# Graph-attention kernel: split source load and digit extraction in the tables stage, per-edge logit add moved to TensorE, and the layer-norm tail regrouped and spread over two DMA queues

A Trainium2 kernel in raw Bass, reviewed for correctness before it was run.

## The reference

~~~python
import numpy as np
import jax
import jax.numpy as jnp
def _softmax(x, axis=-1):
    return jax.nn.softmax(x, axis=axis)
def _gelu(x):
    return jax.nn.gelu(x, approximate=True)
def _silu(x):
    return jax.nn.silu(x)
def _sigmoid(x):
    return jax.nn.sigmoid(x)
def _layernorm(x, axis=-1, eps=1e-05):
    m = jnp.mean(x, axis=axis, keepdims=True)
    v = jnp.var(x, axis=axis, keepdims=True)
    return (x - m) / jnp.sqrt(v + eps)
def _scatter_add(tgt, idx, src, axis=0):
    return tgt.at[idx].add(src)
def _segment_sum(src, seg, n):
    return jax.ops.segment_sum(src, seg, n)
kernel_name = 'mk_gnn_resnorm_d1_gnn_r8_e929a3'
def setup_inputs(seed: int=0):
    np.random.seed(seed)
    _w = jnp.asarray
    def _rec_inputs():
        import jax
        import jax.numpy as jnp
        _gk = jax.random.key(seed)
        x = -0.000202 + 1 * jax.random.normal(jax.random.fold_in(_gk, 1), (12500, 64), jnp.float32)
        _s = jax.random.randint(jax.random.fold_in(_gk, 2), (200000,), 0, 12500, jnp.int32)
        _d = jax.random.randint(jax.random.fold_in(_gk, 3), (200000,), 0, 12500, jnp.int32)
        _loop = jnp.arange(12500, dtype=jnp.int32)
        src = jnp.concatenate([_s, _d, _loop])
        dst = jnp.concatenate([_d, _s, _loop])
        _o = jnp.argsort(dst, stable=True)
        src = src[_o]
        dst = dst[_o]
        edge_attr_18 = 0.000175535 + 1.00015 * jax.random.normal(jax.random.fold_in(_gk, 11), (412500, 18), jnp.float32)
        return (x, src, dst, edge_attr_18)
    x, src, dst, edge_attr_18 = _rec_inputs()
    def _L0_gnn_setup():
        import jax, jax.numpy as jnp
        import numpy as np
        N = 12500
        E = 200000
        DIM = 64
        H = 4
        D = 8
        DH = D * H
        VD = DIM // H
        RPE_IN = 18
        key = jax.random.key(seed)
        ks = jax.random.split(key, 12)
        x = jax.random.normal(ks[0], (N, DIM), dtype=jnp.float32)
        edge_index = jax.random.randint(ks[1], (2, E), 0, N, dtype=jnp.int64)
        edge_attr = jax.random.normal(ks[2], (E, RPE_IN), dtype=jnp.float32)
        sc = lambda fan_in: 1.0 / np.sqrt(fan_in)
        qkv_w = jax.random.uniform(ks[3], (DIM, 2 * DH + DIM), jnp.float32, -sc(DIM), sc(DIM))
        qkv_b = jax.random.uniform(ks[4], (2 * DH + DIM,), jnp.float32, -sc(DIM), sc(DIM))
        k_rpe_w = jax.random.uniform(ks[5], (RPE_IN, DH), jnp.float32, -sc(RPE_IN), sc(RPE_IN))
        k_rpe_b = jax.random.uniform(ks[6], (DH,), jnp.float32, -sc(RPE_IN), sc(RPE_IN))
        q_rpe_w = jax.random.uniform(ks[7], (RPE_IN, DH), jnp.float32, -sc(RPE_IN), sc(RPE_IN))
        q_rpe_b = jax.random.uniform(ks[8], (DH,), jnp.float32, -sc(RPE_IN), sc(RPE_IN))
        v_rpe_w = jax.random.uniform(ks[9], (RPE_IN, DIM), jnp.float32, -sc(RPE_IN), sc(RPE_IN))
        v_rpe_b = jax.random.uniform(ks[10], (DIM,), jnp.float32, -sc(RPE_IN), sc(RPE_IN))
        return {'x': x, 'edge_index': edge_index, 'edge_attr': edge_attr, 'qkv_w': qkv_w, 'qkv_b': qkv_b, 'k_rpe_w': k_rpe_w, 'k_rpe_b': k_rpe_b, 'q_rpe_w': q_rpe_w, 'q_rpe_b': q_rpe_b, 'v_rpe_w': v_rpe_w, 'v_rpe_b': v_rpe_b}
    _L0_gnn_all = _L0_gnn_setup()
    _L0_gnn_in = {k: v for k, v in _L0_gnn_all.items() if k in ('qkv_w', 'qkv_b', 'k_rpe_w', 'k_rpe_b', 'q_rpe_w', 'q_rpe_b', 'v_rpe_w', 'v_rpe_b')}
    del _L0_gnn_all
    return {'x': x, 'src': src, 'dst': dst, 'edge_attr_18': edge_attr_18, 'L0_gnn_qkv_w': _L0_gnn_in['qkv_w'], 'L0_gnn_qkv_b': _L0_gnn_in['qkv_b'], 'L0_gnn_k_rpe_w': _L0_gnn_in['k_rpe_w'], 'L0_gnn_k_rpe_b': _L0_gnn_in['k_rpe_b'], 'L0_gnn_q_rpe_w': _L0_gnn_in['q_rpe_w'], 'L0_gnn_q_rpe_b': _L0_gnn_in['q_rpe_b'], 'L0_gnn_v_rpe_w': _L0_gnn_in['v_rpe_w'], 'L0_gnn_v_rpe_b': _L0_gnn_in['v_rpe_b']}
def reference(x, src, dst, edge_attr_18, L0_gnn_qkv_w, L0_gnn_qkv_b, L0_gnn_k_rpe_w, L0_gnn_k_rpe_b, L0_gnn_q_rpe_w, L0_gnn_q_rpe_b, L0_gnn_v_rpe_w, L0_gnn_v_rpe_b):
    import jax
    import jax.numpy as jnp
    def _L0_gnn_ref(x, edge_index, edge_attr, qkv_w, qkv_b, k_rpe_w, k_rpe_b, q_rpe_w, q_rpe_b, v_rpe_w, v_rpe_b):
        import jax, jax.numpy as jnp
        import numpy as np
        N = 12500
        E = 200000
        DIM = 64
        H = 4
        D = 8
        DH = D * H
        VD = DIM // H
        RPE_IN = 18
        n = x.shape[0]
        e = edge_index.shape[1]
        qkv = x @ qkv_w + qkv_b
        q = qkv[:, :DH].reshape(n, H, D)
        k = qkv[:, DH:2 * DH].reshape(n, H, D)
        v = qkv[:, 2 * DH:].reshape(n, H, VD)
        s = edge_index[0]
        t = edge_index[1]
        scale = jnp.float32(D) ** (-0.5)
        qe = q[s] * scale
        qe = qe + (edge_attr @ q_rpe_w + q_rpe_b).reshape(e, H, D)
        ke = k[t] + (edge_attr @ k_rpe_w + k_rpe_b).reshape(e, H, D)
        ve = v[t] + (edge_attr @ v_rpe_w + v_rpe_b).reshape(e, H, VD)
        compat = jnp.einsum('ehd,ehd->eh', qe, ke)
        m = jax.ops.segment_max(compat, s, num_segments=n)
        ex = jnp.exp(compat - m[s])
        den = jax.ops.segment_sum(ex, s, num_segments=n)
        attn = ex / (den[s] + 1e-16)
        msg = (ve * attn[..., None]).reshape(e, DIM)
        out = jax.ops.segment_sum(msg, s, num_segments=n)
        return out
    edge_index = jnp.stack([src, dst])
    x = _layernorm(x + _L0_gnn_ref(x, edge_index, edge_attr_18, L0_gnn_qkv_w, L0_gnn_qkv_b, L0_gnn_k_rpe_w, L0_gnn_k_rpe_b, L0_gnn_q_rpe_w, L0_gnn_q_rpe_b, L0_gnn_v_rpe_w, L0_gnn_v_rpe_b), axis=-1)
    return x
_drawn_inputs = setup_inputs
def setup_inputs(seed=0):
    import zlib
    import numpy as np
    out = dict(_drawn_inputs(seed))
    spreads = {}
    factors = {}
    for name, (base, spread) in spreads.items():
        noise = np.random.default_rng([zlib.crc32(name.encode()), seed]).standard_normal(out[name].shape)
        drawn = base * np.exp(spread * noise) if base else spread * noise
        out[name] = jnp.asarray(drawn.astype(out[name].dtype))
    for name, factor in factors.items():
        out[name] = (out[name] * factor).astype(out[name].dtype)
    return out
~~~

## The kernel before

This version passed the check below.

Parts that the change does not touch are left out, as marked.

~~~python
import math
from contextlib import ExitStack
import numpy as np
import concourse.bass as bass
from concourse import mybir
F32 = mybir.dt.float32
BF16 = mybir.dt.bfloat16
I16 = mybir.dt.int16
I32 = mybir.dt.int32
ALU = mybir.AluOpType
ACT = mybir.ActivationFunctionType
AX = mybir.AxisListType
P = 128
N, E = 12500, 412500
DIM, H, D = 64, 4, 8
DH, VD = H * D, DIM // H
ATTR = 18
NB = math.ceil(N / P)
NN = NB * P
CT = 4
CE = CT * P
NU = 8
NS = 4
NCH = math.ceil(E / (CE * NU)) * NU
EP = NCH * CE
NT = NCH * CT
KV = DH + DIM
REC = KV + H
K0, V0 = H, H + DH
ROW = 104
WP = 101
WG = NCH // WP
WIN = 32
K_ROWS = WIN + ATTR + 1
FEAT = KV + DH
BIG = 2.0 ** 100
S0 = 56
SP = 24
SUM = 4
RB = 4
GN = 14
SX = 16
RROWS = EP + S0 + SX
XG = 7
# ... lines 45 to 47 left out
def gnn_kernel(nc, x, xT, src_lin, src_tiles, dst_lin, dst_tiles, attr, qkv_w, qkv_b, k_rpe_w, k_rpe_b,
               q_rpe_w, q_rpe_b, v_rpe_w, v_rpe_b, out):
    id_dram = nc.dram_tensor("id_dram", (NCH, 3, CE), I16, kind="Internal").ap()
    win_dram = nc.dram_tensor("win_dram", (NCH,), I32, kind="Internal").ap()
    over_dram = nc.dram_tensor("over_dram", (NCH,), F32, kind="Internal").ap()
    kv_dram = nc.dram_tensor("kv_dram", (NN, KV), F32, kind="Internal").ap()
    rec_dram = nc.dram_tensor("rec_dram", (RROWS, ROW), F32, kind="Internal").ap()
    with ExitStack() as keep:
        def kept(name, shape, dt=F32):
            return keep.enter_context(nc.sbuf_tensor(name, shape, dt))
        T = dict(
# ... lines 59 to 73 left out
        T["lo_f"] = digits.enter_context(nc.sbuf_tensor("lo_f", [P, NT], F32))
        T["hi_f"] = digits.enter_context(nc.sbuf_tensor("hi_f", [P, NT], F32))
        T["src_f"] = digits.enter_context(nc.sbuf_tensor("src_f", [P, NT], F32))
# ... lines 77 to 82 left out
def tables_stage(nc, T, xT, src_lin, src_tiles, dst_lin, qkv_w, qkv_b, k_rpe_w, k_rpe_b,
# ... lines 84 to 87 left out
    base, deg, w_attr = (T[k] for k in ("base", "deg", "w_attr"))
    win_row, flag = T["win_row"], T["flag"]
    GT, PAIRS, NG = 16, 8, 2
    SIGNS = 6
    HPAIRS = (GT - SIGNS) // 2
    GROUPS = NT // GT
    NXG = NB // XG
    with ExitStack() as ctx:
        def sb(name, shape, dt=F32):
            return ctx.enter_context(nc.sbuf_tensor(name, shape, dt))
        def sem(name):
            return ctx.enter_context(nc.semaphore(name))
        iota_i = sb("iota_i", [P, P], I32)
# ... lines 101 to 130 left out
        ps_hist = ctx.enter_context(nc.psum_tensor("ps_hist", [P, 512], F32))
        ps_sign = ctx.enter_context(nc.psum_tensor("ps_sign", [P, 512], F32))
        ps_half = ctx.enter_context(nc.psum_tensor("ps_half", [P, 512], F32))
        ps_row = ctx.enter_context(nc.psum_tensor("ps_row", [P, 512], F32))
        ps_x = [ctx.enter_context(nc.psum_tensor(f"ps_x{i}", [P, 8, P], F32)) for i in range(2)]
        src_in, srcl_in, dst_in = sem("src_in"), sem("srcl_in"), sem("dst_in")
        w_zero, w_in, wq_in, x_ones = sem("w_zero"), sem("w_in"), sem("wq_in"), sem("x_ones")
        iotas, consts, diag = sem("iotas"), sem("consts"), sem("diag")
        steps = sem("steps")
        lo_made, lo_out = sem("lo_made"), sem("lo_out")
        loc_made, loc_out = sem("loc_made"), sem("loc_out")
        win_made, win_out, win_in, flag_made = sem("win_made"), sem("win_out"), sem("win_in"), sem("flag_made")
        narrowed, widened = sem("narrowed"), sem("widened")
        one_rows, tallied = sem("one_rows"), sem("tallied")
        half_made, half_copied, hi_signs = sem("half_made"), sem("half_copied"), sem("hi_signs")
        sums_made, rows_summed = sem("sums_made"), sem("rows_summed")
        tail_zero, tail_out = sem("tail_zero"), sem("tail_out")
        x_in = [sem(f"x_in{i}") for i in range(2)]
        x_done, q_read = sem("x_done"), sem("q_read")
        kv_made = sem("kv_made")
        kv_out = [sem(f"kv_out{i}") for i in range(2)]
        n_w = 6
        row_parts = ((0, WP // 32 * 32), (WP // 32 * 32, WP))
        block = ctx.enter_context(nc.Block())
        @block.sync
        def _(sp):
            sp.dma_start(src_i[:, :], src_tiles).then_inc(src_in, 16)
            sp.dma_start(w_qkv[0:DIM, :], qkv_w).then_inc(wq_in, 16)
            sp.dma_start(w_qkv[DIM:DIM + 1, :], row_of(qkv_b)).then_inc(wq_in, 16)
            sp.wait_ge(x_ones, 2)
            for i in range(2):
                sp.dma_start(xt[i][0:DIM, :], xT[:, i * XG * P:(i + 1) * XG * P]).then_inc(x_in[i], 16)
            for linear, rows, arrived in ((dst_lin, dst_l, dst_in), (src_lin, srcl_i, srcl_in)):
                linear = linear.rearrange("(p g e) -> p g e", p=WP, g=WG)
                for p0, p1 in row_parts:
                    sp.dma_start(rows[p0:p1, :, :], linear[p0:p1, :, :]).then_inc(arrived, 16)
            sp.wait_ge(w_zero, 1)
            for c, w, b in ((0, k_rpe_w, k_rpe_b), (DH, v_rpe_w, v_rpe_b), (KV, q_rpe_w, q_rpe_b)):
# ... lines 169 to 191 left out
            with sp.Fori(0, NXG // 2 - 1) as it:
                for i in range(2):
                    sp.wait_ge(x_done, 2 * it + i + 1)
                    sp.dma_start(xt[i][0:DIM, :], xT[:, bass.ds((2 * it + 2 + i) * XG * P, XG * P)]).then_inc(x_in[i], 16)
                    table_out(2 * it + i, i)
            for i in range(2):
# ... lines 198 to 206 left out
        def _(pool):
            pool.iota(iota_i[:, :], pattern=[[1, P]], base=0, channel_multiplier=0).then_inc(iotas, 1)
            pool.iota(iota_pi[:, :], pattern=[[0, 1]], base=0, channel_multiplier=1).then_inc(iotas, 1)
            pool.memset(ident[:, :], 0.0).then_inc(diag, 1)
            pool.memset(later[:, :], 1.0).then_inc(diag, 1)
            pool.wait_ge(diag, 2)
            pool.affine_select(out=ident[:, :], in_=ident[:, :], compare_op=ALU.not_equal, fill=1.0,
                               base=0, pattern=[[-1, P]], channel_multiplier=1).then_inc(diag, 1)
            pool.affine_select(out=later[:, :], in_=later[:, :], compare_op=ALU.is_gt, fill=0.0,
                               base=0, pattern=[[1, P]], channel_multiplier=-1).then_inc(diag, 1)
            pool.memset(tail[:, :], 0.0).then_inc(tail_zero, 1)
            pool.wait_ge(diag, 4)
        @block.vector
        def _(dve):
            n = 0
            def step(ins):
                nonlocal n
                n += 1
                ins.then_inc(steps, 1)
                dve.wait_ge(steps, n)
            dve.memset(xt[0][DIM:DIM + 1, :], 1.0).then_inc(x_ones, 1)
            dve.memset(xt[1][DIM:DIM + 1, :], 1.0).then_inc(x_ones, 1)
            dve.memset(w_attr[:, :], 0.0).then_inc(w_zero, 1)
            dve.memset(zeros[:, :], 0.0).then_inc(consts, 1)
            dve.memset(ones[:, :], 1.0).then_inc(consts, 1)
            dve.wait_ge(iotas, 2)
            dve.tensor_copy(iota_row[:, :], iota_i[:, :]).then_inc(consts, 1)
            dve.tensor_copy(iota_f[:, :], iota_i[:, :]).then_inc(consts, 1)
            dve.tensor_copy(iota_p[:, :], iota_pi[:, :]).then_inc(consts, 1)
            dve.wait_ge(consts, 5)
            dve.tensor_single_scalar(cols_half[:, :], iota_f[:, 0:NB + 1], -0.5, ALU.add).then_inc(half_made, 1)
            step(dve.tensor_copy(value[:, :, :], iota_row[:, :].unsqueeze(2).broadcast_to((P, P, 2))))
            dve.wait_ge(src_in, 16)
            step(dve.tensor_single_scalar(dig_i[:, :], src_i[:, :], P - 1, ALU.bitwise_and))
            dve.tensor_copy(lo_w[:, :], dig_i[:, :]).then_inc(narrowed, 1)
            dve.wait_ge(narrowed, 1)
            step(dve.tensor_single_scalar(dig_i[:, :], src_i[:, :], 7, ALU.arith_shift_right))
            dve.tensor_copy(hi_w[:, :], dig_i[:, :]).then_inc(narrowed, 1)
            dve.wait_ge(narrowed, 2)
            dve.tensor_copy(src_f[:, :], src_i[:, :]).then_inc(narrowed, 1)
            def one_hots(g, i):
                def tiles(t, pairs, n):
                    return t[:, bass.ds(GT * g, 2 * pairs)].rearrange("p (k a t) -> p k a t", a=1, t=2).broadcast_to((P, pairs, n, 2))
                dve.wait_ge(tallied, g + 1)
                dve.tensor_tensor(h_lo[i][:, :, :, :], value[:, :, :].unsqueeze(1).broadcast_to((P, PAIRS, P, 2)), tiles(lo_w, PAIRS, P),
                                  ALU.is_equal)
                dve.tensor_tensor(h_hi[i][:, :, :, :], value[:, 0:NB, :].unsqueeze(1).broadcast_to((P, HPAIRS, NB, 2)), tiles(hi_w, HPAIRS, NB),
                                  ALU.is_equal).then_inc(one_rows, 1)
            FIRST = 12
            with dve.Fori(0, FIRST // NG) as it:
                for i in range(NG):
                    one_hots(NG * it + i, i)
            dve.wait_ge(dst_in, 32)
            step(dve.tensor_reduce(win_f[:, :], dst_l[:, :, :], AX.X, ALU.min))
            step(dve.tensor_single_scalar(win_f[:, :], win_f[:, :], float(NN - WIN), ALU.min))
            step(dve.tensor_reduce(over[:, :], dst_l[:, :, :], AX.X, ALU.max))
# ... lines 263 to 280 left out
            for g in range(GROUPS - NG, GROUPS):
                one_hots(g, g % NG)
            dve.wait_ge(tallied, NG + GROUPS)
            step(dve.tensor_copy(signs[:, :], ps_sign[:, 0:NB + 1]))
            step(dve.tensor_sub(signs[:, 0:NB], signs[:, 0:NB], signs[:, 1:NB + 1]))
# ... lines 286 to 291 left out
            step(dve.tensor_copy(row_base[:, :], ps_row[:, 0:1]))
            step(dve.tensor_sub(incl[:, NB - 1:NB], incl[:, NB - 1:NB], deg[:, NB - 1:NB]))
            step(dve.tensor_scalar(base[:, :], incl[:, :], row_base[:, 0:1], None, ALU.add))
            dve.wait_ge(loc_made, WG)
            dve.wait_ge(flag_made, 1)
            dve.wait_ge(lo_made, 2)
            dve.wait_ge(narrowed, 3)
        @block.tensor
        def _(pe):
            pe.sem_inc(tallied, NG)
            pe.wait_ge(consts, 5)
            for ps in (ps_hist, ps_sign):
                nc.tensor.matmul(ps[:, 0:NB + 1], zeros[:, :], zeros[:, 0:NB + 1], start=True, stop=False,
                                 skip_group_check=True)
            def tally(g, i):
                pe.wait_ge(one_rows, g + 1)
                for k in range(GT - SIGNS):
                    nc.tensor.matmul(ps_hist[:, 0:NB], h_lo[i][:, k // 2, :, k % 2], h_hi[i][:, k // 2, :, k % 2],
                                     start=False, stop=False, skip_group_check=True)
                pe.wait_ge(hi_signs, g + 1)
                for k in range(GT - SIGNS, GT):
                    last = nc.tensor.matmul(ps_sign[:, 0:NB + 1], h_lo[i][:, k // 2, :, k % 2], s_hi[i][:, k - (GT - SIGNS), :],
                                            start=False, stop=False, skip_group_check=True)
                last.then_inc(tallied, 1)
            pe.wait_ge(wq_in, 32)
            with pe.Fori(0, NXG // 2) as it:
                for i in range(2):
                    for b in range(XG):
                        tally(2 * XG * it + XG * i + b, (XG * i + b) % NG)
                        if b == 0:
                            pe.wait_ge(x_in[i], 16 * it + 16)
                            pe.wait_ge(q_read, 2 * it + i + 1)
                        last = nc.tensor.matmul(ps_x[i][:, b, :], xt[i][:, b * P:(b + 1) * P], w_qkv[:, :],
                                                start=True, stop=True)
                    last.then_inc(x_done, 1)
            with pe.Fori(NB // NG, GROUPS // NG) as it:
                for i in range(NG):
                    tally(NG * it + i, i)
            pe.wait_ge(sums_made, 1)
            pe.wait_ge(diag, 4)
            nc.tensor.matmul(ps_row[:, 0:1], later[:, :], incl[:, NB - 1:NB], start=True,
                             stop=True).then_inc(rows_summed, 1)
        @block.scalar
        def _(act):
            act.sem_inc(q_read, 2)
            for i in range(2):
                act.sem_inc(kv_out[i], 16)
            act.wait_ge(narrowed, 2)
            act.activation(lo_f[:, :], lo_w[:, :], ACT.Copy).then_inc(widened, 1)
            act.activation(hi_f[:, :], hi_w[:, :], ACT.Copy).then_inc(widened, 1)
            act.wait_ge(half_made, 1)
            act.activation(ps_half[:, 0:NB + 1], cols_half[:, :], ACT.Copy).then_inc(half_copied, 1)
            act.wait_ge(half_copied, 1)
            act.wait_ge(widened, 2)
            def higher(g, i):
                act.wait_ge(tallied, g + 1)
                for k in range(SIGNS):
                    last = act.activation(s_hi[i][:, k, :], ps_half[:, 0:NB + 1], ACT.Sign, scale=-1.0,
                                          bias=hi_f[:, bass.ds(GT * g + GT - SIGNS + k, 1)])
                last.then_inc(hi_signs, 1)
            def tables(xg, i, turn):
                act.wait_ge(x_done, xg + 1)
                act.wait_ge(kv_out[i], 16 * turn + 16)
                act.activation(kvt[i][:, :, :], ps_x[i][:, 0:XG, DH:DH + KV], ACT.Copy).then_inc(kv_made, 1)
                act.activation(q_tab[:, bass.ds(xg * XG, XG), :], ps_x[i][:, 0:XG, 0:DH], ACT.Copy,
                               scale=float(D) ** -0.5).then_inc(q_read, 1)
            def groups_of(xg, i, turn, before):
                for b in range(XG):
                    higher(XG * xg + b, (XG * i + b) % NG)
                    if b == 1 and before:
                        tables(xg - 1, (i - 1) % 2, turn + (i - 1) // 2)
            groups_of(0, 0, 0, False)
            with act.Fori(0, NXG // 2 - 1) as it:
                groups_of(2 * it + 1, 1, it, True)
                groups_of(2 * it + 2, 0, it + 1, True)
            groups_of(NXG - 1, 1, NXG // 2 - 1, True)
            with act.Fori(NB // NG, NB // NG + 1) as it:
                for i in range(NG):
                    higher(NG * it + i, i)
# ... lines 371 to 374 left out
def sort_stage(nc, T, x, attr, dst_tiles, id_dram, kv_dram, rec_dram):
# ... lines 376 to 378 left out
    with ExitStack() as ctx:
        def sb(name, shape, dt=F32):
            return ctx.enter_context(nc.sbuf_tensor(name, shape, dt))
        def sem(name):
            return ctx.enter_context(nc.semaphore(name))
# ... lines 384 to 395 left out
        more_dram = nc.dram_tensor("more_dram", (NB,), I32, kind="Internal").ap()
# ... lines 397 to 409 left out
        def pb(name, shape):
            return ctx.enter_context(nc.psum_tensor(name, shape, F32))
        ps_const = ctx.enter_context(nc.psum_tensor("ps_const", [P, 8, P], BF16))
# ... lines 413 to 428 left out
        LOADS = {False: 16 * 3, True: 16 * 2}
        HEAD = 2 * NU
        def steps(eng, step, head=True):
            for u in range(HEAD if head else 0):
                step(u, u % NU, u // NU)
# ... lines 434 to 461 left out
        def send_loop(pool, general):
# ... lines 463 to 482 left out
            LAG = 4
# ... lines 484 to 488 left out
        def vector_loop(dve, general):
# ... lines 490 to 517 left out
            def place(u, j):
                dve.wait_ge(kv_copied, u + 1)
                dve.wait_ge(placed, u + 1)
                dve.wait_ge(ranked, u + 1)
                dve.tensor_tensor(place_i[j][:, :], first[j][:, :], rank[j][:, :], ALU.add).then_inc(filled, 1)
                dve.tensor_tensor(qk[j % NS][:, :, :], recs[j][:, :, REC:REC + DH], recs[j][:, :, K0:V0], ALU.mult).then_inc(dotted, 1)
            def total(u, j):
                dve.wait_ge(dotted, u + 1)
                dve.tensor_reduce(recs[j][:, :, 0:H], qk[j % NS][:, :, :].rearrange("p j (h d) -> p j h d", h=H),
# ... lines 527 to 609 left out
        def scalar_loop(act, general):
            def records(u, j, turn):
                act.wait_ge(feats, u + 1)
                if not starts(u, NU):
                    act.wait_ge(scattered[j], 16 * CT * turn)
                act.activation(recs[j][:, :, K0:REC + DH], ps_feat[j % 2][:, :, :], ACT.Copy).then_inc(kv_copied, 1)
            def offsets(u, j, turn):
                act.wait_ge(loaded[j], LOADS[general] * turn + LOADS[general])
                if not starts(u, NS):
                    act.wait_ge(looked, u - NS + 1)
                act.activation(lo_hotT[j % NS][:, :], ids_b[j][:, 0, :], ACT.Abs, bias=minus_p[:, 0:1]).then_inc(lo_off, 1)
                if not general:
                    act.activation(edge_in[j][0:WIN, :], ids_b[j][0:WIN, 2, :], ACT.Abs, bias=minus_p[0:WIN, 0:1]).then_inc(dst_off, 1)
            def turned(u, j):
                act.wait_ge(lo_off, u + 1)
                act.activation(lo_hotT[j % NS][:, :], lo_hotT[j % NS][:, :], ACT.Relu, scale=-1.0, bias=one[:, 0:1]).then_inc(lo_hotT_made, 1)
                if not general:
                    act.wait_ge(dst_off, u + 1)
                    act.activation(edge_in[j][0:WIN, :], edge_in[j][0:WIN, :], ACT.Relu, scale=-1.0,
                                   bias=one[0:WIN, 0:1]).then_inc(dst_hotT_made, 1)
            def step(u, j, turn):
                ahead, ahead_turn = slot(j, turn, -2)
# ... lines 632 to 634 left out
                act.wait_ge(counted, u + 1)
                act.activation(free_rec[(j + 1) % 2][:, :], ps_cnt[:, 0:NB], ACT.Copy).then_inc(table_ready, 1)
                if soon:
                    records(u, j, turn)
# ... lines 639 to 648 left out
            records(NCH - 1, (NCH - 1) % NU, NCH // NU - 1)
        def both_ways(eng, loop):
            general = eng.value_load(flag[0:1, 0:1], min_val=0, max_val=1)
            with eng.If(general < 1):
# ... lines 653 to 674 left out
        def _(dve):
# ... lines 676 to 678 left out
            dve.memset(one[:, :], 1.0).then_inc(biases, 1)
            dve.tensor_copy(ident_b[:, :], ident[:, :]).then_inc(const_in, 1)
            dve.memset(ones_b[:, :], 1.0).then_inc(const_in, 1)
            dve.tensor_copy(number_b[:, :], iota_p[:, :].broadcast_to((P, P))).then_inc(const_in, 1)
# ... lines 683 to 686 left out
            dve.wait_ge(more_steps, 1)
            dve.tensor_scalar(most[:, :], most[:, :], float(SX - 1 - S0), 0.0, ALU.add, ALU.max).then_inc(more_steps, 1)
            dve.wait_ge(more_steps, 2)
            dve.tensor_copy(more_i[:, :], most[:, :]).then_inc(more_steps, 1)
            dve.wait_ge(more_steps, 3)
            dve.tensor_single_scalar(more_i[:, :], more_i[:, :], int(math.log2(SX)), ALU.arith_shift_right).then_inc(more_made, 1)
            both_ways(dve, vector_loop)
        @block.tensor
        def _(pe):
            nc.tensor.matmul(ps_cnt[:, 0:NB], ident[:, :], base[:, :], start=True, stop=False, skip_group_check=True)
            nc.tensor.transpose(ps_look[1][0:NB, 0, :], deg[:, :], ident[:, :]).then_inc(deg_up, 1)
            pe.wait_ge(const_in, 4)
            for k, turned in enumerate((number_b,) + (ones_b,) * (CT - 1) + (later_b,)):
                last = nc.tensor.transpose(ps_const[:, k, :], turned[:, :], ident_b[:, :])
# ... lines 701 to 703 left out
        def _(act):
            act.activation(free_rec[0][:, :], base[:, :], ACT.Copy).then_inc(table_ready, 1)
            act.wait_ge(biases, 2)
            both_ways(act, scalar_loop)
def attend_stage(nc, T, rec_dram, out):
    iota_f, ident, q_tab, base, deg, y, more = (T[k] for k in ("iota_f", "ident", "q_tab", "base", "deg", "y", "more"))
    with ExitStack() as ctx:
        def sb(name, shape, dt=F32):
            return ctx.enter_context(nc.sbuf_tensor(name, shape, dt))
        def sem(name):
            return ctx.enter_context(nc.semaphore(name))
        def pb(name, shape):
            return ctx.enter_context(nc.psum_tensor(name, shape, F32))
# ... lines 717 to 752 left out
            sem(n) for n in ("start_made", "idx_made", "q_up", "qk_made", "dotted_all", "past_made", "known_made", "with_known",
                             "topped", "expd", "dve_spent", "summed"))
        whole, den_safe, den_inv, scaled, added, cut_made = (
            sem(n) for n in ("whole", "den_safe", "den_inv", "scaled", "added", "cut_made"))
        prob_copied, pool_spent = sem("prob_copied"), sem("pool_spent")
        xi_made, xr_in, x_maxed, x_expd, x_steps = (sem(n) for n in ("xi_made", "xr_in", "x_maxed", "x_expd", "x_steps"))
        gathers = sem("gathers")
        MORE = 16
        SH = (S0 - SP) // 2
        def steps(eng, step):
            for b in range(2):
                step(b, b, 0)
            with eng.Fori(0, (NB - 2 - RB) // RB) as it:
                for j in range(RB):
                    step(RB * it + 2 + j, 2 + j, it)
            for b in range(NB - RB, NB):
                step(b, b % RB, b // RB)
        def is_last(b, n):
            return isinstance(b, int) and b >= NB - n
        def is_first(b, n):
            return isinstance(b, int) and b < n
        def by_head(t):
            return t.rearrange("p (h d) -> p h d", h=H)
        def further(eng, b, passes, one):
            m = eng.value_load(more[0:1, bass.ds(b, 1)], min_val=0, max_val=EP)
            with eng.If(m > 0):
                with eng.Fori(0, m):
                    one(eng.snap(passes))
                    eng.reg_add(passes, passes, 1)
        def count(eng, name):
            passes = eng.alloc_register(name)
            eng.reg_mov(passes, 0)
            return passes
        block = ctx.enter_context(nc.Block())
        @block.sync
        def _(sp):
            full = N // P
            for g in range(NB // GN):
                sp.wait_ge(normed, g + 1)
                b0, b1 = g * GN, min((g + 1) * GN, full)
                sp.dma_start(out[b0 * P:b1 * P, :].rearrange("(b p) f -> p b f", p=P), y[:, b0:b1, :]).then_inc(y_out, 16)
            sp.dma_start(out[full * P:N, :], y[0:N - full * P, full, :]).then_inc(y_out, 16)
            sp.wait_ge(y_out, 16 * (NB // GN + 1))
        @block.gpsimd
        def _(pool):
            def gather(r, b):
                pool.tensor_copy(idx[r][:, :], start_i[:, bass.ds(b, 1)]).then_inc(idx_made, 1)
                pool.wait_ge(idx_made, b + 1)
# ... lines 801 to 803 left out
            def edge_part(r, b, turn):
                i = r % 2
                if not is_first(b, 2):
                    pool.wait_ge(with_known, b - 1)
                pool.wait_ge(rec_in[r], 16 * turn + 16)
                pool.wait_ge(past_made, b + 1)
                pool.tensor_tensor(known[i][:, :, :].rearrange("p h s -> p s h"), rec[r][:, :, 0:H],
                                   past[i][:, :].unsqueeze(2).broadcast_to((P, S0, H)), ALU.subtract).then_inc(known_made, 1)
            def add_on(b, j):
                r, i = j % RB, j % 2
# ... lines 814 to 818 left out
                pool.wait_ge(scaled, b + 1)
                pool.tensor_tensor(row, acc[i][:, :], row, ALU.add).then_inc(added, 1)
            def step(b, j, turn):
                r, i = j % RB, j % 2
                pool.wait_ge(prob_copied, b + 1)
                if not is_first(b, 2):
                    pool.wait_ge(summed, b - 1)
                products_of_values(pool, rec[r], prob_s[i][:, :, :], msg[i], S0 - SP, S0).then_inc(pool_spent, 1)
                if not is_last(b, 2):
                    edge_part((j + 2) % RB, b + 2, turn + (j + 2) // RB)
# ... lines 829 to 847 left out
            steps(pool, step)
            for b in range(NB - 2, NB):
                further(pool, b, passes, gather_more)
                add_on(b, b)
        @block.tensor
        def _(pe):
            def step(b, j, turn):
                i = j % 2
                pe.wait_ge(dve_spent, b + 1)
                pe.wait_ge(pool_spent, b + 1)
                for k in range(0, S0, SUM):
                    last = nc.tensor.matmul(ps_sum[i][:, 0:SUM, :], ident[:, :], msg[i][:, k:k + SUM, :], start=(k == 0),
                                            stop=(k + SUM == S0))
                last.then_inc(summed, 1)
            steps(pe, step)
        @block.vector
        def _(dve):
            n = 0
            def end(ins):
                nonlocal n
                n += 1
                ins.then_inc(ends, 1)
                dve.wait_ge(ends, n)
            dve.memset(eps[:, :], 1e-5).then_inc(eps_set, 1)
            dve.memset(tiny[:, :], 1e-16).then_inc(eps_set, 1)
            dve.tensor_copy(start_i[:, :], base[:, :]).then_inc(start_made, 1)
            dve.tensor_scalar(cut[:, :], deg[:, :], -BIG, BIG, ALU.mult, ALU.add).then_inc(cut_made, 1)
            for i in range(2):
                end(dve.memset(ps_lg[i][:, :, S0:S0 + 1], -BIG / 2))
            end(dve.tensor_single_scalar(left[:, :], deg[:, :], -float(S0), ALU.add))
            end(dve.tensor_scalar(next_x[:, :], base[:, :], float(S0), float(EP), ALU.add, ALU.min))
            def logit_ops(b, j, turn):
                r, i = j % RB, j % 2
                lg = ps_lg[i][:, :, 0:S0]
                def dot():
                    dve.wait_ge(rec_in[r], 16 * turn + 16)
                    dve.wait_ge(q_up, b + 1)
                    dve.tensor_tensor(qk[i][:, :, :], rec[r][:, :, K0:V0], ps_q[i][:, 0:DH].unsqueeze(1).broadcast_to((P, S0, DH)),
                                      ALU.mult).then_inc(qk_made, 1)
                def total():
                    dve.wait_ge(qk_made, b + 1)
                    dve.tensor_reduce(lg.rearrange("p h s -> p s h"), qk[i][:, :, :].rearrange("p s (h d) -> p s h d", h=H), AX.X,
                                      ALU.add).then_inc(dotted_all, 1)
                def edge():
                    dve.wait_ge(dotted_all, b + 1)
                    dve.wait_ge(known_made, b + 1)
                    dve.tensor_tensor(lg, lg, known[i][:, :, :], ALU.add).then_inc(with_known, 1)
                def top():
                    dve.wait_ge(with_known, b + 1)
                    dve.tensor_reduce(neg[r][:, :], ps_lg[i][:, :, 0:S0 + 1], AX.X, ALU.max, negate=True).then_inc(topped, 1)
                return dot, total, edge, top
            def sum_ops(b, j):
                r, i = j % RB, j % 2
                def gather_sums():
                    dve.wait_ge(summed, b + 1)
                    dve.wait_ge(added, b + 1)
                    dve.tensor_reduce(acc[i][:, :], ps_sum[i][:, 0:SUM, :].rearrange("p s f -> p f s"), AX.X,
                                      ALU.add).then_inc(whole, 1)
                def more():
                    further(dve, b, passes, lambda done: one_more(b, r, i, done))
                def invert():
                    dve.wait_ge(den_safe, b + 1)
                    dve.reciprocal(den[r][:, :], den[r][:, :]).then_inc(den_inv, 1)
                return gather_sums, more, invert
            def one_more(b, r, i, done):
# ... lines 913 to 941 left out
                chain(dve.tensor_reduce(acc_x[:, :], msg_x[:, :, :].rearrange("p s f -> p f s"), AX.X, ALU.add))
                chain(dve.tensor_tensor(acc[i][:, :], acc[i][:, :], acc_x[:, :], ALU.add))
                assert kx == MORE, kx
            def step(b, j, turn):
                r, i = j % RB, j % 2
                nothing = lambda: None
                dot, total, edge, top = (nothing,) * 4 if is_last(b, 1) else logit_ops(b + 1, j + 1, turn + (j + 1) // RB)
                gather_sums, more, invert = (nothing,) * 3 if is_first(b, 2) else sum_ops(b - 2, j - 2)
                gather_sums()
                dot()
                more()
                dve.wait_ge(prob_copied, b + 1)
                products_of_values(dve, rec[r], ps_prob[i][:, :, 0:SH], msg[i], 0, SH)
                total()
                invert()
                products_of_values(dve, rec[r], ps_prob[i][:, :, SH:2 * SH], msg[i], SH, 2 * SH).then_inc(dve_spent, 1)
                edge()
                top()
            passes = count(dve, "dve_passes")
            for op in logit_ops(0, 0, 0):
                op()
            steps(dve, step)
            for b in range(NB - 2, NB):
                for op in sum_ops(b, b):
                    op()
            dve.wait_ge(added, NB + 2)
            dve.wait_ge(squared, NB)
            for g in range(NB // GN):
                rows = y[:, g * GN:(g + 1) * GN, :]
                dve.tensor_tensor(rows, rows, minus_mean[:, g * GN:(g + 1) * GN].unsqueeze(2).broadcast_to((P, GN, DIM)),
                                  ALU.add).then_inc(centred, 1)
            dve.wait_ge(rooted, 1)
            end(dve.reciprocal(rstd[:, :], rstd[:, :]))
            for g in range(NB // GN):
                rows = y[:, g * GN:(g + 1) * GN, :]
                dve.wait_ge(centred, g + 1)
                dve.tensor_tensor(rows, rows, rstd[:, g * GN:(g + 1) * GN].unsqueeze(2).broadcast_to((P, GN, DIM)),
                                  ALU.mult).then_inc(normed, 1)
        @block.scalar
        def _(act):
            def query(b, j):
                if not is_first(b, 2):
                    act.wait_ge(qk_made, b - 1)
                act.activation(ps_q[j % 2][:, 0:DH], q_tab[:, bass.ds(b, 1), :].rearrange("p a f -> p (a f)"), ACT.Copy).then_inc(q_up, 1)
            def mask(b, j):
                i = j % 2
                if not is_first(b, 2):
                    act.wait_ge(known_made, b - 1)
                act.activation(past[i][:, :], iota_f[:, 0:S0], ACT.Relu, scale=BIG, bias=cut[:, bass.ds(b, 1)]).then_inc(past_made, 1)
            def exps(p, logits, negated, total, done):
                for h in range(H):
                    last = act.activation(p[:, h, :], logits[:, h, :], ACT.Exp, bias=negated[:, h:h + 1],
                                          accum_out=total[:, h:h + 1])
                last.then_inc(done, 1)
            def softmax(b, j):
                act.wait_ge(topped, b + 1)
                exps(ps_prob[j % 2][:, :, 0:S0], ps_lg[j % 2][:, :, 0:S0], neg[j % RB], den[j % RB], expd)
                act.wait_ge(expd, b + 1)
                act.activation(den[j % RB][:, :], den[j % RB][:, :], ACT.Identity, bias=tiny[:, 0:1]).then_inc(den_safe, 1)
                if not is_first(b, 2):
                    act.wait_ge(pool_spent, b - 1)
                act.activation(prob_s[j % 2][:, :, :], ps_prob[j % 2][:, :, S0 - SP:S0], ACT.Copy).then_inc(prob_copied, 1)
            def one_more(done):
                act.wait_ge(x_maxed, done + 1)
# ... lines 1006 to 1017 left out
            def statistics(b):
                row = y[:, bass.ds(b, 1), :].rearrange("p a f -> p (a f)")
                act.wait_ge(added, b + 3)
                act.activation(spread_out[:, 0, :], row, ACT.Copy, scale=-1.0 / DIM,
                               accum_out=minus_mean[:, bass.ds(b, 1)]).then_inc(averaged, 1)
                act.wait_ge(averaged, b + 1)
                act.activation(spread_out[:, 1, :], row, ACT.Square, bias=minus_mean[:, bass.ds(b, 1)],
                               accum_out=rstd[:, bass.ds(b, 1)]).then_inc(squared, 1)
            act.wait_ge(cut_made, 1)
            for b in range(2):
                mask(b, b)
                query(b, b)
            passes = count(act, "act_passes")
            act.wait_ge(eps_set, 2)
            softmax(0, 0)
            steps(act, step)
            for b in range(NB - 2, NB):
                further(act, b, passes, one_more)
                statistics(b)
            act.wait_ge(eps_set, 2)
            act.wait_ge(squared, NB)
            act.activation(rstd[:, :], rstd[:, :], ACT.Sqrt, bias=eps[:, 0:1], scale=1.0 / DIM).then_inc(rooted, 1)
def products_of_values(eng, rec, prob, msg, s0, s1):
    return eng.tensor_tensor(
        msg[:, s0:s1, :].rearrange("p s (h d) -> p s h d", h=H),
        rec[:, s0:s1, V0:REC].rearrange("p s (h d) -> p s h d", h=H),
        prob.rearrange("p h s -> p s h").unsqueeze(3).broadcast_to((P, s1 - s0, H, VD)), ALU.mult)
def kernel(x, src, dst, edge_attr_18, L0_gnn_qkv_w, L0_gnn_qkv_b, L0_gnn_k_rpe_w, L0_gnn_k_rpe_b,
# ... lines 1046 to 1067 left out
    for name, a in arrays.items():
        a = np.ascontiguousarray(a)
        feed[f"in_{name}"] = a
        args.append(nc.dram_tensor(f"in_{name}", a.shape, mybir.dt.from_np(a.dtype), kind="ExternalInput").ap())
    args.append(nc.dram_tensor("out_y", (N, DIM), F32, kind="ExternalOutput").ap())
# ... lines 1073 to 1076 left out
~~~

## The change

The first histogram groups should start once a 112-column head of the source indices has landed, so the load, the digit extraction and the widening copy into `hi_f` are cut into a head and a rest, and the `src_f` conversion goes to GpSimd. In the attention stage the add of `known` onto the logits leaves VectorE: an identity matmul accumulates it into `ps_lg`, after an opening matmul has set the written-bits of those columns. At the end, six of the seven row groups are centred, rooted, scaled and stored ahead of the last group, with stores alternating between the SP and ACT queues.

~~~diff
--- before.py
+++ after.py
@@ -90,8 +90,9 @@
     GT, PAIRS, NG = 16, 8, 2
     SIGNS = 6
     HPAIRS = (GT - SIGNS) // 2
     GROUPS = NT // GT
+    HEAD = XG * GT
     NXG = NB // XG
     with ExitStack() as ctx:
         def sb(name, shape, dt=F32):
             return ctx.enter_context(nc.sbuf_tensor(name, shape, dt))
@@ -139,9 +140,9 @@
         steps = sem("steps")
         lo_made, lo_out = sem("lo_made"), sem("lo_out")
         loc_made, loc_out = sem("loc_made"), sem("loc_out")
         win_made, win_out, win_in, flag_made = sem("win_made"), sem("win_out"), sem("win_in"), sem("flag_made")
-        narrowed, widened = sem("narrowed"), sem("widened")
+        narrowed, widened, src_wide, src_first = sem("narrowed"), sem("widened"), sem("src_wide"), sem("src_first")
         one_rows, tallied = sem("one_rows"), sem("tallied")
         half_made, half_copied, hi_signs = sem("half_made"), sem("half_copied"), sem("hi_signs")
         sums_made, rows_summed = sem("sums_made"), sem("rows_summed")
         tail_zero, tail_out = sem("tail_zero"), sem("tail_out")
@@ -153,9 +154,10 @@
         row_parts = ((0, WP // 32 * 32), (WP // 32 * 32, WP))
         block = ctx.enter_context(nc.Block())
         @block.sync
         def _(sp):
-            sp.dma_start(src_i[:, :], src_tiles).then_inc(src_in, 16)
+            for c0, c1, arrived in ((0, HEAD, src_first), (HEAD, NT, src_in)):
+                sp.dma_start(src_i[:, c0:c1], src_tiles[:, c0:c1]).then_inc(arrived, 16)
             sp.dma_start(w_qkv[0:DIM, :], qkv_w).then_inc(wq_in, 16)
             sp.dma_start(w_qkv[DIM:DIM + 1, :], row_of(qkv_b)).then_inc(wq_in, 16)
             sp.wait_ge(x_ones, 2)
             for i in range(2):
@@ -214,8 +216,12 @@
                                base=0, pattern=[[-1, P]], channel_multiplier=1).then_inc(diag, 1)
             pool.affine_select(out=later[:, :], in_=later[:, :], compare_op=ALU.is_gt, fill=0.0,
                                base=0, pattern=[[1, P]], channel_multiplier=-1).then_inc(diag, 1)
             pool.memset(tail[:, :], 0.0).then_inc(tail_zero, 1)
+            pool.wait_ge(src_first, 16)
+            pool.wait_ge(src_in, 16)
+            pool.tensor_copy(src_f[:, :], src_i[:, :]).then_inc(src_wide, 1)
+            pool.wait_ge(src_wide, 1)
             pool.wait_ge(diag, 4)
         @block.vector
         def _(dve):
             n = 0
@@ -235,16 +241,16 @@
             dve.tensor_copy(iota_p[:, :], iota_pi[:, :]).then_inc(consts, 1)
             dve.wait_ge(consts, 5)
             dve.tensor_single_scalar(cols_half[:, :], iota_f[:, 0:NB + 1], -0.5, ALU.add).then_inc(half_made, 1)
             step(dve.tensor_copy(value[:, :, :], iota_row[:, :].unsqueeze(2).broadcast_to((P, P, 2))))
-            dve.wait_ge(src_in, 16)
-            step(dve.tensor_single_scalar(dig_i[:, :], src_i[:, :], P - 1, ALU.bitwise_and))
-            dve.tensor_copy(lo_w[:, :], dig_i[:, :]).then_inc(narrowed, 1)
-            dve.wait_ge(narrowed, 1)
-            step(dve.tensor_single_scalar(dig_i[:, :], src_i[:, :], 7, ALU.arith_shift_right))
-            dve.tensor_copy(hi_w[:, :], dig_i[:, :]).then_inc(narrowed, 1)
-            dve.wait_ge(narrowed, 2)
-            dve.tensor_copy(src_f[:, :], src_i[:, :]).then_inc(narrowed, 1)
+            def digits(part, c0, c1):
+                dve.wait_ge(src_in if part else src_first, 16)
+                step(dve.tensor_single_scalar(dig_i[:, c0:c1], src_i[:, c0:c1], P - 1, ALU.bitwise_and))
+                dve.tensor_copy(lo_w[:, c0:c1], dig_i[:, c0:c1]).then_inc(narrowed, 1)
+                dve.wait_ge(narrowed, 2 * part + 1)
+                step(dve.tensor_single_scalar(dig_i[:, c0:c1], src_i[:, c0:c1], 7, ALU.arith_shift_right))
+                dve.tensor_copy(hi_w[:, c0:c1], dig_i[:, c0:c1]).then_inc(narrowed, 1)
+                dve.wait_ge(narrowed, 2 * part + 2)
             def one_hots(g, i):
                 def tiles(t, pairs, n):
                     return t[:, bass.ds(GT * g, 2 * pairs)].rearrange("p (k a t) -> p k a t", a=1, t=2).broadcast_to((P, pairs, n, 2))
                 dve.wait_ge(tallied, g + 1)
@@ -252,9 +258,14 @@
                                   ALU.is_equal)
                 dve.tensor_tensor(h_hi[i][:, :, :, :], value[:, 0:NB, :].unsqueeze(1).broadcast_to((P, HPAIRS, NB, 2)), tiles(hi_w, HPAIRS, NB),
                                   ALU.is_equal).then_inc(one_rows, 1)
             FIRST = 12
-            with dve.Fori(0, FIRST // NG) as it:
+            digits(0, 0, HEAD)
+            with dve.Fori(0, HEAD // GT // NG) as it:
+                for i in range(NG):
+                    one_hots(NG * it + i, i)
+            digits(1, HEAD, NT)
+            with dve.Fori(HEAD // GT // NG, FIRST // NG) as it:
                 for i in range(NG):
                     one_hots(NG * it + i, i)
             dve.wait_ge(dst_in, 32)
             step(dve.tensor_reduce(win_f[:, :], dst_l[:, :, :], AX.X, ALU.min))
@@ -294,9 +305,9 @@
             step(dve.tensor_scalar(base[:, :], incl[:, :], row_base[:, 0:1], None, ALU.add))
             dve.wait_ge(loc_made, WG)
             dve.wait_ge(flag_made, 1)
             dve.wait_ge(lo_made, 2)
-            dve.wait_ge(narrowed, 3)
+            dve.wait_ge(narrowed, 4)
         @block.tensor
         def _(pe):
             pe.sem_inc(tallied, NG)
             pe.wait_ge(consts, 5)
@@ -335,15 +346,14 @@
         def _(act):
             act.sem_inc(q_read, 2)
             for i in range(2):
                 act.sem_inc(kv_out[i], 16)
-            act.wait_ge(narrowed, 2)
-            act.activation(lo_f[:, :], lo_w[:, :], ACT.Copy).then_inc(widened, 1)
-            act.activation(hi_f[:, :], hi_w[:, :], ACT.Copy).then_inc(widened, 1)
             act.wait_ge(half_made, 1)
             act.activation(ps_half[:, 0:NB + 1], cols_half[:, :], ACT.Copy).then_inc(half_copied, 1)
+            act.wait_ge(narrowed, 2)
+            act.activation(hi_f[:, 0:HEAD], hi_w[:, 0:HEAD], ACT.Copy).then_inc(widened, 1)
             act.wait_ge(half_copied, 1)
-            act.wait_ge(widened, 2)
+            act.wait_ge(widened, 1)
             def higher(g, i):
                 act.wait_ge(tallied, g + 1)
                 for k in range(SIGNS):
                     last = act.activation(s_hi[i][:, k, :], ps_half[:, 0:NB + 1], ACT.Sign, scale=-1.0,
@@ -360,8 +370,12 @@
                     higher(XG * xg + b, (XG * i + b) % NG)
                     if b == 1 and before:
                         tables(xg - 1, (i - 1) % 2, turn + (i - 1) // 2)
             groups_of(0, 0, 0, False)
+            act.wait_ge(narrowed, 4)
+            act.activation(hi_f[:, HEAD:NT], hi_w[:, HEAD:NT], ACT.Copy).then_inc(widened, 1)
+            act.activation(lo_f[:, :], lo_w[:, :], ACT.Copy).then_inc(widened, 1)
+            act.wait_ge(widened, 3)
             with act.Fori(0, NXG // 2 - 1) as it:
                 groups_of(2 * it + 1, 1, it, True)
                 groups_of(2 * it + 2, 0, it + 1, True)
             groups_of(NXG - 1, 1, NXG // 2 - 1, True)
@@ -755,8 +769,9 @@
         whole, den_safe, den_inv, scaled, added, cut_made = (
             sem(n) for n in ("whole", "den_safe", "den_inv", "scaled", "added", "cut_made"))
         prob_copied, pool_spent = sem("prob_copied"), sem("pool_spent")
         xi_made, xr_in, x_maxed, x_expd, x_steps = (sem(n) for n in ("xi_made", "xr_in", "x_maxed", "x_expd", "x_steps"))
+        opened = sem("opened")
         gathers = sem("gathers")
         MORE = 16
         SH = (S0 - SP) // 2
         def steps(eng, step):
@@ -782,17 +797,21 @@
         def count(eng, name):
             passes = eng.alloc_register(name)
             eng.reg_mov(passes, 0)
             return passes
+        EARLY = NB // GN - 1
+        def rows_out(eng, g):
+            full = N // P
+            eng.wait_ge(normed, g + 1)
+            b0, b1 = g * GN, min((g + 1) * GN, full)
+            eng.dma_start(out[b0 * P:b1 * P, :].rearrange("(b p) f -> p b f", p=P), y[:, b0:b1, :]).then_inc(y_out, 16)
+            if b1 == full:
+                eng.dma_start(out[full * P:N, :], y[0:N - full * P, full, :]).then_inc(y_out, 16)
         block = ctx.enter_context(nc.Block())
         @block.sync
         def _(sp):
-            full = N // P
-            for g in range(NB // GN):
-                sp.wait_ge(normed, g + 1)
-                b0, b1 = g * GN, min((g + 1) * GN, full)
-                sp.dma_start(out[b0 * P:b1 * P, :].rearrange("(b p) f -> p b f", p=P), y[:, b0:b1, :]).then_inc(y_out, 16)
-            sp.dma_start(out[full * P:N, :], y[0:N - full * P, full, :]).then_inc(y_out, 16)
+            for g in range(0, NB // GN, 2):
+                rows_out(sp, g)
             sp.wait_ge(y_out, 16 * (NB // GN + 1))
         @block.gpsimd
         def _(pool):
             def gather(r, b):
@@ -850,16 +869,27 @@
                 further(pool, b, passes, gather_more)
                 add_on(b, b)
         @block.tensor
         def _(pe):
+            def edge(b, j):
+                i = j % 2
+                pe.wait_ge(dotted_all, b + 1)
+                pe.wait_ge(known_made, b + 1)
+                nc.tensor.matmul(ps_lg[i][:, :, 0:S0], ident[:, :], known[i][:, :, :], start=False, stop=True,
+                                 skip_group_check=True).then_inc(with_known, 1)
             def step(b, j, turn):
                 i = j % 2
+                if not is_last(b, 1):
+                    edge(b + 1, j + 1)
                 pe.wait_ge(dve_spent, b + 1)
                 pe.wait_ge(pool_spent, b + 1)
                 for k in range(0, S0, SUM):
                     last = nc.tensor.matmul(ps_sum[i][:, 0:SUM, :], ident[:, :], msg[i][:, k:k + SUM, :], start=(k == 0),
                                             stop=(k + SUM == S0))
                 last.then_inc(summed, 1)
+            for i in range(2):
+                nc.tensor.matmul(ps_lg[i][:, :, 0:S0], ident[:, :], q_tab[:, 0:H * S0 // DH, :], start=True, stop=True).then_inc(opened, 1)
+            edge(0, 0)
             steps(pe, step)
         @block.vector
         def _(dve):
             n = 0
@@ -871,8 +901,9 @@
             dve.memset(eps[:, :], 1e-5).then_inc(eps_set, 1)
             dve.memset(tiny[:, :], 1e-16).then_inc(eps_set, 1)
             dve.tensor_copy(start_i[:, :], base[:, :]).then_inc(start_made, 1)
             dve.tensor_scalar(cut[:, :], deg[:, :], -BIG, BIG, ALU.mult, ALU.add).then_inc(cut_made, 1)
+            dve.wait_ge(opened, 2)
             for i in range(2):
                 end(dve.memset(ps_lg[i][:, :, S0:S0 + 1], -BIG / 2))
             end(dve.tensor_single_scalar(left[:, :], deg[:, :], -float(S0), ALU.add))
             end(dve.tensor_scalar(next_x[:, :], base[:, :], float(S0), float(EP), ALU.add, ALU.min))
@@ -887,16 +918,12 @@
                 def total():
                     dve.wait_ge(qk_made, b + 1)
                     dve.tensor_reduce(lg.rearrange("p h s -> p s h"), qk[i][:, :, :].rearrange("p s (h d) -> p s h d", h=H), AX.X,
                                       ALU.add).then_inc(dotted_all, 1)
-                def edge():
-                    dve.wait_ge(dotted_all, b + 1)
-                    dve.wait_ge(known_made, b + 1)
-                    dve.tensor_tensor(lg, lg, known[i][:, :, :], ALU.add).then_inc(with_known, 1)
                 def top():
                     dve.wait_ge(with_known, b + 1)
                     dve.tensor_reduce(neg[r][:, :], ps_lg[i][:, :, 0:S0 + 1], AX.X, ALU.max, negate=True).then_inc(topped, 1)
-                return dot, total, edge, top
+                return dot, total, top
             def sum_ops(b, j):
                 r, i = j % RB, j % 2
                 def gather_sums():
                     dve.wait_ge(summed, b + 1)
@@ -944,9 +971,9 @@
                 assert kx == MORE, kx
             def step(b, j, turn):
                 r, i = j % RB, j % 2
                 nothing = lambda: None
-                dot, total, edge, top = (nothing,) * 4 if is_last(b, 1) else logit_ops(b + 1, j + 1, turn + (j + 1) // RB)
+                dot, total, top = (nothing,) * 3 if is_last(b, 1) else logit_ops(b + 1, j + 1, turn + (j + 1) // RB)
                 gather_sums, more, invert = (nothing,) * 3 if is_first(b, 2) else sum_ops(b - 2, j - 2)
                 gather_sums()
                 dot()
                 more()
@@ -954,30 +981,41 @@
                 products_of_values(dve, rec[r], ps_prob[i][:, :, 0:SH], msg[i], 0, SH)
                 total()
                 invert()
                 products_of_values(dve, rec[r], ps_prob[i][:, :, SH:2 * SH], msg[i], SH, 2 * SH).then_inc(dve_spent, 1)
-                edge()
                 top()
             passes = count(dve, "dve_passes")
             for op in logit_ops(0, 0, 0):
                 op()
             steps(dve, step)
-            for b in range(NB - 2, NB):
-                for op in sum_ops(b, b):
-                    op()
-            dve.wait_ge(added, NB + 2)
-            dve.wait_ge(squared, NB)
-            for g in range(NB // GN):
+            def centre(g):
                 rows = y[:, g * GN:(g + 1) * GN, :]
                 dve.tensor_tensor(rows, rows, minus_mean[:, g * GN:(g + 1) * GN].unsqueeze(2).broadcast_to((P, GN, DIM)),
                                   ALU.add).then_inc(centred, 1)
-            dve.wait_ge(rooted, 1)
-            end(dve.reciprocal(rstd[:, :], rstd[:, :]))
-            for g in range(NB // GN):
+            def scale(g):
                 rows = y[:, g * GN:(g + 1) * GN, :]
                 dve.wait_ge(centred, g + 1)
                 dve.tensor_tensor(rows, rows, rstd[:, g * GN:(g + 1) * GN].unsqueeze(2).broadcast_to((P, GN, DIM)),
                                   ALU.mult).then_inc(normed, 1)
+            dve.wait_ge(squared, EARLY * GN)
+            centre(0)
+            centre(1)
+            for op in sum_ops(NB - 2, NB - 2):
+                op()
+            for g in range(2, EARLY):
+                centre(g)
+            for op in sum_ops(NB - 1, NB - 1):
+                op()
+            dve.wait_ge(rooted, 1)
+            end(dve.reciprocal(rstd[:, 0:EARLY * GN], rstd[:, 0:EARLY * GN]))
+            for g in range(EARLY):
+                scale(g)
+            dve.wait_ge(added, NB + 2)
+            dve.wait_ge(squared, NB)
+            centre(EARLY)
+            dve.wait_ge(rooted, 2)
+            end(dve.reciprocal(rstd[:, EARLY * GN:NB], rstd[:, EARLY * GN:NB]))
+            scale(EARLY)
         @block.scalar
         def _(act):
             def query(b, j):
                 if not is_first(b, 2):
@@ -1030,14 +1068,19 @@
             passes = count(act, "act_passes")
             act.wait_ge(eps_set, 2)
             softmax(0, 0)
             steps(act, step)
+            def root(b0, b1):
+                act.wait_ge(squared, b1)
+                act.activation(rstd[:, b0:b1], rstd[:, b0:b1], ACT.Sqrt, bias=eps[:, 0:1], scale=1.0 / DIM).then_inc(rooted, 1)
             for b in range(NB - 2, NB):
                 further(act, b, passes, one_more)
+            root(0, EARLY * GN)
+            for b in range(NB - 2, NB):
                 statistics(b)
-            act.wait_ge(eps_set, 2)
-            act.wait_ge(squared, NB)
-            act.activation(rstd[:, :], rstd[:, :], ACT.Sqrt, bias=eps[:, 0:1], scale=1.0 / DIM).then_inc(rooted, 1)
+            root(EARLY * GN, NB)
+            for g in range(1, NB // GN, 2):
+                rows_out(act, g)
 def products_of_values(eng, rec, prob, msg, s0, s1):
     return eng.tensor_tensor(
         msg[:, s0:s1, :].rearrange("p s (h d) -> p s h d", h=H),
         rec[:, s0:s1, V0:REC].rearrange("p s (h d) -> p s h d", h=H),
~~~

## The check

The check is the build for the chip, then a run in the instruction-level simulator with its race detector on. The run must end, and the outputs must be finite and agree with the reference within bounds. The ways it can end:

A. it passes
B. a data race: two accesses to the same memory (SBUF, PSUM or DRAM) that nothing orders, a PSUM bank conflict among them
C. a semaphore race: a wait that different increments can meet, or an increment or clear that is not ordered with a wait and can change what the wait sees
D. deadlock or hang: instructions wait on each other for ever, whether the build finds the cycle, the simulator stops, or the run times out
E. NaN or inf turns up in an output or on the way
F. wrong values: finite, but they differ from the reference by more than the check allows
G. a read of memory that was never written or still holds another tile's data, or an access out of bounds
H. the build refuses the kernel: no space, an operand or instruction that the hardware rules do not allow, or a check of the builder such as low-precision accumulation
I. the chip stops the program with an error

## The review, before the run

Sizes: NB=98, NT=3232, GROUPS=202, HEAD=7·16=112, EARLY=6, EARLY·GN=84.

**Logit add on TensorE (highest risk).** `total()` writes `ps_lg` from VectorE, then `edge` runs a matmul with `start=False`. This adds only where the written-bit is set. The opener with `start=True` sets the bits of exactly `[:, :, 0:S0]`. The Trainium skill's PSUM page says VectorE writes neither set nor clear the bits, so every later trip adds to the fresh dot product.

- The bits survive only if no other `start=True` hits the same bank. The allocations are not shown. `ps_sum[i][:, 0:SUM, :]`, `ps_q[i][:, 0:DH]` and `ps_lg[i][:, :, S0:S0+1]` look like bank-sized tensors, and four pairs make eight banks.
- The opener's junk from `q_tab` is fully overwritten by `total`. Column S0 is set after `dve.wait_ge(opened, 2)`, so that memset cannot collide with the opener.
- The opener's output is [128,4,56] and its moving operand is [128,7,32]. Both hold 224 elements, but a builder that compares shapes would refuse it. This is the place that deserves the least trust.
- Numerics: `known` reaches about -56·2^100, finite in fp32, and 0 times that is 0. Identity matmuls in fp32 already carry `base` and `msg`. `known` is written on all partitions, so no NaN spreads through the contraction.

**Ordering on `ps_lg[i]`.** VectorE's `total(b+1)` follows `prob_copied >= b+1`, so ACT has finished reading that bank for b-1. PE waits for `dotted_all` and `known_made`, `top` waits for `with_known`, and ACT waits for `topped`. No two engines share the bank at once.

**Reuse of `known[i]`.** Pool waits `with_known >= b-1`, which is now raised by the PE read of b-2. That is correct.

**PE order.** `edge(b+1)` precedes the sums of b. It needs `dotted_all` b+2, which VectorE raises before `dve_spent` b+1. It also needs `known_made` b+2, from Pool's step b-1, before `pool_spent` b+1. No cycle arises. `edge(0)` plus steps 0..96 gives 98 increments, and step 97 skips it. Parity holds in the loop (b=2..93, j=2..5) and in the last four.

**Tables stage.**
- VectorE does groups 0..5, then `digits(1)`, then 6..11. Group 6 uses columns below 112.
- ACT's groups 0..6 read `hi_f` up to column 111, covered by `widened` 1. Before later groups it waits `narrowed` 4 and `widened` 3.
- `digits(1)` is reached after six groups, which needs `tallied` 6: the initial 2 plus groups 0..3. ACT has already supplied those signs, so ACT waiting on `narrowed` 4 does not close a loop.
- `dig_i` is protected by `narrowed` 2·part+1 between its two uses, and the two parts are disjoint columns.
- Pool waits for both loads before writing `src_f`, and `src_wide` is awaited before its block ends.

**Tail.**
- `squared >= 84` means the statistics, and so the residual adds, of rows 0..83 are done. `centre(0)` to `centre(5)` touch only those. Blocks 96 and 97 use other columns of `y`, `minus_mean` and `rstd`.
- ACT now runs both `further` calls before `root(0, 84)`. VectorE finishes `sum_ops(97)` before `rooted` 1, and Pool's `add_on(96)` needs only `invert(96)`. No wait points backwards.
- `root(84, 98)` waits `squared` 98. The second reciprocal waits `rooted` 2. `centred` and `normed` still rise in group order.
- Dropping the second `eps_set` wait is safe, since ACT waited for it before `softmax(0, 0)`.

**Stores.** SP issues groups 0, 2, 4, 6 plus the partial block (5 DMAs), and ACT issues 1, 3, 5. That gives 8·16=128, which equals `16 * (NB // GN + 1)`. Only the full total is awaited, so two queues sharing `y_out` cannot satisfy it early. Only g=6 has b1 = 97 = full.

Chances: A 82%, B 3%, C 1%, D 2%, E 1%, F 4%, G 1%, H 5%, I 1%.

Forecast: A

## The result

The version passed the check. It also gave the right result on a Trainium2 chip.

## Which parts matter

Each of these was run through the same check:

- the change without its part at lines 218 to 298 (from `pool.wait_ge(diag, 4)`) of the kernel before: deadlocked ("DeadlockException: Deadlock detected! / simulate(): machine quiescent with 19 timeline(s) still parked — deadlock: /   core 0 I-10996: parked on SemWait { wait: SyncWait { sync_type: semaphore, id: 124, ant_name: Some("tallied"), wait_mode: sem_ge_reg, wait_value: None, wait_reg: Some("DVE_tmp_206") }, receive_overhead_ns: 11 }")
- the change without its part at lines 789 to 875 (from `full = N // P`) of the kernel before: deadlocked ("DeadlockException: Deadlock detected! / simulate(): machine quiescent with 20 timeline(s) still parked — deadlock: /   core 0 I-10393: parked on DeviceAcquire { device: Engine { engine: Activation, component: WAIT_STAGE }, role: OTHER, parts: DeviceParts { mask: 65535, mode: 0 } }")

## Why

The version passed the check and also gave the right result on a chip. Two runs with a part left out show which waits its producers must feed.

**`narrowed` and the split of the digits.** The new vector code raises `narrowed` four times, twice per call of `digits`. The scalar engine relies on that with `act.wait_ge(narrowed, 4)` after `groups_of(0, 0, 0, False)`.

The first run put the old vector code back, which raises `narrowed` only three times. It deadlocked. In code order the scalar engine finishes groups 0 to 6 and then stops at the wait for 4. The tensor engine then gets only seven values of `hi_signs`, so `tallied` stops at 2 + 7 = 9. The vector engine's `one_hots` for group 9 needs 10. The printed parked wait, on `tallied` with register `DVE_tmp_206`, fits this; the trip itself is counted, not printed.

In the full change the wait closes no loop. `digits(1, HEAD, NT)` comes after HEAD // GT // NG = 3 trips, which is groups 0 to 5. Group 5 needs `tallied` 6, which is 2 plus groups 0 to 3, and the scalar engine has signed those before its wait. Had that wait stood before `groups_of(0, ...)`, `tallied` would stay at 2. `one_hots` for group 2 would then wait for 3, and `digits(1, ...)` behind it would never run (not run). Columns are disjoint: `hi_f[:, 0:HEAD]` serves groups 0 to 6, and the rest waits for `widened` 3.

**`with_known` has one producer.** The second run restored lines 789 to 875, so the tensor engine's `edge`, the opener and the `opened` wait placed before line 875 were gone, while the vector engine's old `edge` stayed removed. Nothing then raised `with_known`. The vector engine's first `top` waits for it, and the scalar engine's `softmax(0, 0)` waits behind for `topped`. The printed message names a parked Activation instruction, which fits; the other 19 timelines are not shown.

In the full change there are 1 + 97 increments for 98 blocks, because `if not is_last(b, 1):` skips the last step. Without that guard the last step would wait for `dotted_all` 99, which the vector engine does not raise (not run).

**Adding onto engine-written PSUM.** `edge` uses `start=False`, so it adds only where the written-bit is set. The Trainium skill's PSUM page states that vector writes leave those bits alone. The opener with `start=True` addresses the same columns, `[:, :, 0:S0]`, and so sets them once for each buffer. `dve.wait_ge(opened, 2)` keeps the opener ahead of the memset of column S0 and of the first `total`. Without that wait it could overwrite the logits or meet vector access to the bank (not run). Without the opener, a clear bit would make the first `edge` on a buffer replace the dot product (not run).

**Bank order.** `total` for b+1 follows `dve.wait_ge(prob_copied, b + 1)`, so the scalar engine has finished with that buffer. `edge` follows `dotted_all`, and `top` follows `with_known`. `known[i]` is reused only after `with_known`, now raised by the matmul that reads it.

**Numbers.** `known` reaches about -56·2^100, which is finite in fp32, so each zero of the identity gives zero. Infinite fillers would give 0·inf and spread NaN across partitions (not run).

**Tail.** `centre(0)` to `centre(5)` touch row blocks 0 to 83 of `y` only, after `squared` 84. Five stores on SP and three on ACT give 8·16 = 128, which equals `16 * (NB // GN + 1)`.

**Not settled.** No run removes the opener, the `opened` wait or the new tail alone. The allocations of `ps_lg` and its neighbours are left out, so bank sharing is closed by the pass rather than by a line.

## On a chip

This version also ran right on a chip, so for its values the pass is confirmed once. The Trainium skill's PSUM page says written-bits persist, within one runtime process, from whatever kernel ran before on that core; in the code the opener sets the bits that `edge` relies on, but no run shown varies that earlier state. Nothing shown tells whether the change is faster.

## The review in hindsight

The forecast was right. The deciding step was the treatment of the logit add: the opener "sets the bits of exactly `[:, :, 0:S0]`", vector writes do not change them, and `dve.wait_ge(opened, 2)` orders the memset behind it.

The count "edge(0) plus steps 0..96 gives 98 increments" covers the semaphore whose missing producer deadlocked the second run. The count of `tallied` 6 before `digits(1)` shows why the scalar wait for `narrowed` 4 is safe; the first run shows what happens when that fourth increment is missing.

The place it trusted least, an output of [128,4,56] against a moving operand of [128,7,32], was accepted by the build. It named that as the place that deserves the least trust, and the printed code does not show whether the builder compares the two shapes. Its reading of `add_on`, that it "needs only `invert(96)`", rests partly on left-out lines; the pass supports the outcome but not that sentence by itself.

## What to carry to other kernels

When a step moves to another engine, check that its semaphore still has a producer, that the increments match the waits over the peeled first and last trips, and that every buffer it reads is now released by the new reader. When one load or conversion is cut in two, recount every wait on its semaphore in all engines, and place the wait for the second part where the engine holding it has already supplied what the producer needs to get there. A matmul that is to add onto nonzero vector-written PSUM needs its written-bits set beforehand by a matmul on the same columns, ordered before the vector write; check also that no other `start=True` matmul into that bank and those partitions clears the bits in between.
